# A change to a kernel

A Trainium2 kernel in raw Bass for eight cores. Each change is traced through the code before it is run; then its result is given, and at the end why.

## The inputs

From the reference program:

~~~python
kernel_name = 'mk_macaron_d1_jaxref_1024_02a5f0'
def setup_inputs(seed: int = 0):
    np.random.seed(seed)
    _w = jnp.asarray
    def _L0_attn_setup():
        import jax, jax.numpy as jnp
        import numpy as np
        D_MODEL = 1024
        N_HEADS = 16
        HEAD_DIM = D_MODEL // N_HEADS
        key = jax.random.key(seed)
        ks = jax.random.split(key, 9)
        B, T = (2, 2048)
        s = 1.0 / np.sqrt(D_MODEL)
        x = jax.random.normal(ks[0], (B, T, D_MODEL), dtype=jnp.float32)
        Wq = jax.random.uniform(ks[1], (D_MODEL, D_MODEL), jnp.float32, -s, s)
        bq = jax.random.uniform(ks[2], (D_MODEL,), jnp.float32, -s, s)
        Wk = jax.random.uniform(ks[3], (D_MODEL, D_MODEL), jnp.float32, -s, s)
        bk = jax.random.uniform(ks[4], (D_MODEL,), jnp.float32, -s, s)
        Wv = jax.random.uniform(ks[5], (D_MODEL, D_MODEL), jnp.float32, -s, s)
        bv = jax.random.uniform(ks[6], (D_MODEL,), jnp.float32, -s, s)
        Wp = jax.random.uniform(ks[7], (D_MODEL, D_MODEL), jnp.float32, -s, s)
        bp = jax.random.uniform(ks[8], (D_MODEL,), jnp.float32, -s, s)
        return {'x': x, 'Wq': Wq, 'bq': bq, 'Wk': Wk, 'bk': bk, 'Wv': Wv, 'bv': bv, 'Wp': Wp, 'bp': bp}
    _L0_attn_in = _L0_attn_setup()
    def _L0_ffn_setup():
        import jax, jax.numpy as jnp
        import numpy as np
        E = 8
        K = 2
        D = 1024
        B, N = (4, 4096)
        DC = 512
        key = jax.random.key(seed)
        ks = jax.random.split(key, 6)
        x = jax.random.normal(ks[0], (B, N, D), jnp.float32)
        cond = jax.random.normal(ks[1], (B, N, DC), jnp.float32)
        mask = jnp.ones((B, N), jnp.float32)
        W_shared = jax.random.normal(ks[2], (D, D), jnp.float32) * 0.02
        W_expert = jax.random.normal(ks[3], (D, D), jnp.float32) * 0.02
        W_gate = jax.random.normal(ks[4], (D, E - 1), jnp.float32) * 0.02
        bias = jnp.zeros((D,), jnp.float32)
        return dict(x=x, cond=cond, mask=mask, W_shared=W_shared, W_expert=W_expert, W_gate=W_gate, bias=bias)
    _L0_ffn_in = _L0_ffn_setup()
    _d = {
        "L0_attn_x": _L0_attn_in["x"],
        "L0_attn_Wq": _L0_attn_in["Wq"],
        "L0_attn_bq": _L0_attn_in["bq"],
        "L0_attn_Wk": _L0_attn_in["Wk"],
        "L0_attn_bk": _L0_attn_in["bk"],
        "L0_attn_Wv": _L0_attn_in["Wv"],
        "L0_attn_bv": _L0_attn_in["bv"],
        "L0_attn_Wp": _L0_attn_in["Wp"],
        "L0_attn_bp": _L0_attn_in["bp"],
        "L0_ffn_cond": _L0_ffn_in["cond"],
        "L0_ffn_mask": _L0_ffn_in["mask"],
        "L0_ffn_W_shared": _L0_ffn_in["W_shared"],
        "L0_ffn_W_expert": _L0_ffn_in["W_expert"],
        "L0_ffn_W_gate": _L0_ffn_in["W_gate"],
        "L0_ffn_bias": _L0_ffn_in["bias"],
    }
    _x0 = _d["L0_attn_x"]
    _d["L0_attn_x"] = jax.random.normal(jax.random.fold_in(jax.random.key(seed), 1), (16, 2048, 1024), dtype=_x0.dtype)
    del _x0
    return _d
~~~

## The kernel

This version passes the check below. Parts that the changes do not touch are left out, as marked.

~~~python
import contextlib
import numpy as np
import concourse.bass as bass
import concourse.mybir as mybir
from concourse.bass_utils import run_bass_kernel_spmd
F32 = mybir.dt.float32
BF16 = mybir.dt.bfloat16
AF = mybir.ActivationFunctionType
ALU = mybir.AluOpType
AX = mybir.AxisListType
D = 1024
SEQ = 2048
NSEQ = 2
NCHUNK = 8
NTILE = 32
DCN = 8
HPN = 8
EPS = 1e-5
SCALE = 0.125
BOUND = -0.55 * SCALE
NXA = 6
NXC = 8
NXN = 4
NQK = 4
NST = 6
QUADS = [(i // 4, i % 4, hp, j, i * HPN + hp) for i in range(NCHUNK) for hp in range(HPN)
         for j in range(0, 4 * (i % 4) + 4, 2)]
NQUAD = len(QUADS)
NUNIT = NCHUNK * HPN
START = [0] * (NUNIT + 1)
DIAG = [0] * (NQUAD + 1)
# ... lines 32 to 34 left out
LAG = 2
RING = 10240
LOC, PRED = [], []
# ... lines 38 to 47 left out
def is_end(k):
    return 0 <= k < NQUAD and k + 1 == START[QUADS[k][4] + 1]
def is_diag(k):
    return 0 <= k < NQUAD and DIAG[k + 1] > DIAG[k]
def k_off(c, j):
    return max(0, j - 4 * c) * 128
def ffn_order(l, i):
    out = []
    for t in range(4):
        for h in range(2):
            out.append(("f", l, 4 * i + t, h))
        if t:
            out.append(("sx", l, 4 * i + t - 1))
    out.append(("sx", l, 4 * i + 3))
    return out
def qkv_order(i):
    return ([("q", i, hp) for hp in range(HPN)] + [("k", i, hp) for hp in range(HPN)]
            + [("v", 4 * i + t, h) for t in range(4) for h in range(2)])
def a_order():
    o = []
    o += [("ld", n) for n in range(4)]
    o += [("wl", j) for j in range(NST)]
    o += [("st", n) for n in range(4)] + [("r", 0, 0)] + [("a", 0, n) for n in range(4)]
    for n in range(4):
        o.append(("t", 0, n))
    for dc in range(DCN):
        o += [("ws", dc), ("wl", 2 * dc + NST), ("wl", 2 * dc + 1 + NST)]
        if dc == 4:
            o += [("ld", 4), ("ld", 5)]
    o += [("ga", 0, 0), ("gb", 0, 0)] + ffn_order(0, 0)
    o += [("r", 1, 0)]
    for n in range(4):
        o += [("a", 1, n), ("t", 1, n)]
    o += [("ld", 6), ("ld", 7)]
    o += [("st", n) for n in range(4, 8)] + [("r", 0, 1)]
    for n in range(4, 8):
        o += [("a", 0, n), ("t", 0, n)]
    o += [("ga", 0, 1), ("gb", 0, 1)]
    cast = list(range(16, 48))
    for e in ffn_order(0, 1):
        o.append(e)
        if e[0] == "f":
            j = cast.pop(0)
            o += [("wc", j), ("wl", j + NST)]
    for i in range(NCHUNK):
        aux = {k: [] for k in range(24)}
        if i < 7:
            aux[1].append(("r", 1, i + 1))
            for t in range(4):
                aux[2 + t].append(("a", 1, 4 * i + 4 + t))
                aux[6 + t].append(("t", 1, 4 * i + 4 + t))
        if i < 6:
            for t in range(4):
                aux[4 + t].append(("ld", 4 * i + 8 + t))
                aux[8 + t].append(("st", 4 * i + 8 + t))
                aux[13 + t].append(("a", 0, 4 * i + 8 + t))
                aux[16 + t].append(("t", 0, 4 * i + 8 + t))
            aux[12].append(("r", 0, i + 2))
            aux[20].append(("ga", 0, i + 2))
            aux[22].append(("gb", 0, i + 2))
        for k, e in enumerate(qkv_order(i)):
            o.append(e)
            if cast:
                j = cast.pop(0)
                o += [("wc", j), ("wl", j + NST)]
            o += aux[k]
            if k == 9:
                o.append(("n", 0, i))
            if k == 17:
                o.append(("n", 1, i))
            if k == 19:
                o.append(("b1", i))
            if k == 21:
                o.append(("b2", i))
        if i < 6:
            o += ffn_order(0, i + 2)
    return o
def c_order():
    o = []
    for i in range(NCHUNK):
        before, after = [], []
        if i == 0:
            o += [("xl", t) for t in range(4)]
        if i:
            f = ffn_order(1, i - 1)
            half = len(f) // 2 if i == 7 else 0
            before, after = f[:half], f[half:]
            if i == 7:
                before = [("ga", 1, 6), ("gb", 1, 6)] + before
        if i in (0, 7):
            o += [("ol", i)]
        o += before
        for t in range(4):
            for h in range(2):
                o.append(("p", 4 * i + t, h))
                if 0 < i < 7 and t + h == 1:
                    o.append(("gb" if t else "ga", 1, i - 1))
        if i < 6:
            o += [("ol", i + 1)]
        rest = [("r", 2, i)] + [("a", 2, 4 * i + t) for t in range(4)]
        for e in after:
            o.append(e)
            if e[0] == "f" and rest:
                o.append(rest.pop(0))
        o += rest + [("t", 2, 4 * i + t) for t in range(4)]
        if i < 7:
            o += [("xl", 4 * i + 4 + t) for t in range(4)]
    return o + [("ga", 1, 7), ("gb", 1, 7)] + ffn_order(1, 7)
HEAVY = ("q", "k", "v", "f", "p")
def make_order():
    other = a_order() + c_order()
    out = []
    state = {"k": 0, "avail": 0, "acc": 0.0, "al": 0, "before": 0}
    def loads():
        u = state["al"]
        while u < NUNIT and START[u + 1] <= state["avail"] and START[PRED[u] + 1] <= max(0, state["k"] - LAG):
            out.append(("al", u))
            u += 1
        state["al"] = u
    def step():
        k = state["k"]
        state["k"] += 1
        out.append(("qd", k))
        v = k - LAG
        if is_end(v):
            out.append(("oe", QUADS[v][4]))
        if is_diag(k - 1):
            out.append(("mk", k - 1))
        loads()
        return [("bc", QUADS[v][4])] if is_end(v) else []
    heavy = [e[0] in HEAVY for e in other]
    first = other.index(("v", 3, 1))
    end = len(other) - 1
    left = 24
    while left:
        left -= heavy[end]
        end -= 1
    total = sum(heavy[first + 1:end + 1])
    p = hold = 0
    late = []
    def flush():
        nonlocal late
        out.extend(late)
        late = [("os", e[1]) for e in late if e[0] == "bc"]
    for n, e in enumerate(other):
        if e[0] == "ol":
            while ("os", HPN * e[1] + HPN - 1) not in out:
                if not late:
                    late = step()
                flush()
        out.append(e)
        if e[0] in HEAVY:
            flush()
        if e[0] == "v" and e[1] % 4 == 3 and e[2] == 1:
            state["avail"] = START[HPN * (e[1] // 4) + HPN]
            loads()
            hold, state["before"] = 3, START[HPN * (e[1] // 4)]
        if n > first and heavy[n]:
            p += 1
            hold -= 1
            todo = NQUAD - state["k"]
            rate = todo / max(1, total - p + 1)
            state["acc"] = min(state["acc"] + rate, 2.0)
            while state["acc"] >= 1 and state["k"] < state["avail"] and (
                    hold <= 0 or state["k"] < state["before"]):
                state["acc"] -= 1
                late += step()
    return out
ORDER = make_order()
SHARED = {}
for _e in ORDER:
    if _e[0] in ("t", "ga", "f", "q", "k", "v", "n", "b2", "bc", "p"):
        _m = len(SHARED)
        SHARED[_e] = (_m % 2, _m // 2)
XNUSE = {}
for _e in ORDER:
    if _e[0] == "a":
        XNUSE[_e] = len(XNUSE)
XNENTRY = {v: k for k, v in XNUSE.items()}
def qk_n(i, hp, is_k):
    return 16 * i + 8 * is_k + hp
def build_program():
    nc = bass.Bass("TRN2", target_bir_lowering=False)
    x_in = nc.dram_tensor("x", [NSEQ * SEQ, D], F32, kind="ExternalInput").ap()
    out = nc.dram_tensor("out", [NSEQ * SEQ, D], F32, kind="ExternalOutput").ap()
    wts = nc.dram_tensor("wts", [D, D], F32, kind="ExternalInput").ap()
    wte = nc.dram_tensor("wte", [D, D], F32, kind="ExternalInput").ap()
    wtq = nc.dram_tensor("wtq", [D, D], F32, kind="ExternalInput").ap()
    wtk = nc.dram_tensor("wtk", [D, D], F32, kind="ExternalInput").ap()
    wtv = nc.dram_tensor("wtv", [D, D], F32, kind="ExternalInput").ap()
    wtp = nc.dram_tensor("wtp", [D, D], F32, kind="ExternalInput").ap()
    wg = nc.dram_tensor("wg", [D, 7], F32, kind="ExternalInput").ap()
    b_q = nc.dram_tensor("b_q", [1, D], F32, kind="ExternalInput").ap()
    b_k = nc.dram_tensor("b_k", [1, D], F32, kind="ExternalInput").ap()
    b_v = nc.dram_tensor("b_v", [1, D], F32, kind="ExternalInput").ap()
    b_p = nc.dram_tensor("b_p", [1, D], F32, kind="ExternalInput").ap()
    b_f = nc.dram_tensor("b_f", [1, D], F32, kind="ExternalInput").ap()
    x1d = nc.dram_tensor("x1d", [NTILE, 128, D], F32, kind="Internal").ap()
    qd = nc.dram_tensor("qd", [NSEQ, HPN, 128, SEQ], BF16, kind="Internal").ap()
    kd = nc.dram_tensor("kd", [NSEQ, HPN, 128, SEQ], BF16, kind="Internal").ap()
    vd = nc.dram_tensor("vd", [NSEQ, HPN, 128, 16, 128], BF16, kind="Internal").ap()
    od = nc.dram_tensor("od", [NCHUNK, HPN, 128, 512], BF16, kind="Internal").ap()
    with contextlib.ExitStack() as st:
        def sb(name, shape, dt):
            return st.enter_context(nc.sbuf_tensor(name, shape, dt))
        def sem(name):
            return st.enter_context(nc.semaphore(name))
        WF = sb("WF", [128, DCN, D], BF16)
        WP = sb("WP", [128, DCN, D], BF16)
        WQKV = sb("WQKV", [128, 3, DCN, D], BF16)
        WGT = sb("WGT", [128, DCN, 7], BF16)
        WGS = sb("WGS", [128, DCN, 7], F32)
        BQ = sb("BQ", [128, DCN], F32)
        BK = sb("BK", [128, DCN], F32)
        BV = sb("BV", [128, D], BF16)
        BP = sb("BP", [128, D], BF16)
        BF = sb("BF", [128, D], BF16)
        TRI = sb("TRI", [128, 128], BF16)
        IDE = sb("IDE", [128, 128], BF16)
        ONES = sb("ONES", [128, 128], BF16)
        SEL = sb("SEL", [128, 2, 128], BF16)
        BD = sb("BD", [128, 2, 32], BF16)
        ATT = sb("ATT", [128, NST * 2 * D], BF16)
        PT = sb("PT", [128, 2, 4, 512], BF16)
        OS = sb("OS", [128, 2, 512], F32)
        DSB = sb("DSB", [128, 2, 512], BF16)
        LNR = sb("LNR", [128, 512], F32)
        RR = sb("RR", [128, 2, 512], F32)
        OTT = sb("OTT", [128, 2, 512], BF16)
        XC = sb("XC", [128, NXA, D], F32)
        XN = sb("XN", [128, NXN, D], BF16)
        XT1 = sb("XT1", [128, DCN, 512], BF16)
        XT2 = sb("XT2", [128, 2, DCN, 512], BF16)
        QKS = sb("QKS", [128, NQK, 512], BF16)
        SQ = sb("SQ", [128, 8, 512], BF16)
        VST = sb("VST", [128, 2, D], BF16)
        BNS = sb("BNS", [128, 2, 12], F32)
        MV = sb("MV", [128, 3, 2, 4, 2], F32)
        LV = sb("LV", [128, 3, 4], F32)
        RS = sb("RS", [128, 3, 2, 4], F32)
        GM = sb("GM", [128, 4], F32)
        GD = sb("GD", [128, 4, 8], F32)
        GE = sb("GE", [128, 4, 8], F32)
        G8 = sb("G8", [128, 4, 8], F32)
        GT = sb("GT", [128, 4], F32)
        GR = sb("GR", [128, 4], F32)
        GW = sb("GW", [128, 4, 2], F32)
        GG = sb("GG", [128, 4], F32)
        NQN = sb("NQN", [128, 2, NCHUNK], F32)
        NM = sb("NM", [128, 1], F32)
        NV = sb("NV", [128, 1], F32)
        DG = sb("DG", [128, 128], BF16)
        MB = sb("MB", [128, NCHUNK, 4, 2], F32)
        PS = st.enter_context(nc.psum_tensor("PS", [128, 8, 512], F32))
        S_BANK, O_BANK, D_BANK, SH_BANK = 0, 4, 5, 6
        OTC = WQKV[:, 0, :, :].rearrange("p c (b f) -> p b c f", b=2)
        XCC = WQKV[:, 1:3, :, :].bitcast(F32).rearrange("p a c f -> p (a c) f").rearrange(
            "p (n m) f -> p n (m f)", n=NXC)
        STG = ATT[:, :].bitcast(F32).rearrange("p (n f) -> p n f", n=NST)
        BST = XT2[:, :, :, :].bitcast(F32).rearrange("p a c f -> p (a c f)").rearrange("p (n f) -> p n f", n=4)
        def xtile(l, n):
            return XC[:, n % NXA, :] if l < 2 else XCC[:, n % NXC, :]
        def qtile(u):
            return ATT[:, LOC[u][0]:LOC[u][0] + 512]
        def ktile(u):
            return ATT[:, LOC[u][0] + 512:(LOC[u][0] + LOC[u][1] + 512) // 2]
        def vtile(u):
            return ATT[:, (LOC[u][0] + LOC[u][1] + 512) // 2:LOC[u][1]]
        def ptile(k):
            if k % 3 < 2:
                return PT[:, k % 3, :, :]
            return ATT[:, RING:RING + 2048].rearrange("p (a f) -> p a f", a=4)
        def sbank(e):
            return PS[:, SH_BANK + SHARED[e][0], :]
        g_c = sem("g_const")
        d_b = sem("d_bias")
        v_c = sem("v_const")
        d_wl = [sem("d_wl%d" % i) for i in range(NST)]
        d_xa = [sem("d_xa%d" % i) for i in range(NXA)]
        d_x1 = [sem("d_x1%d" % i) for i in range(NXA)]
        d_xc = [sem("d_xc%d" % i) for i in range(NXC)]
        d_o = [sem("d_o%d" % i) for i in range(NXC)]
        d_qk = [sem("d_qk%d" % i) for i in range(NQK)]
        d_v = [sem("d_v%d" % i) for i in range(2)]
# ... lines 332 to 339 left out
        v_ws = sem("v_wsum")
        v_s = [sem("v_stats%d" % l) for l in range(3)]
        v_a = [sem("v_apply%d" % l) for l in range(3)]
# ... lines 343 to 345 left out
        a_ch = sem("a_chain")
        a_wc = sem("a_wcast")
        a_r = [sem("a_rstd%d" % l) for l in range(3)]
# ... lines 349 to 353 left out
        g_ot = sem("g_ot")
        def filled(e, entry):
            b, m = SHARED[entry]
            e.wait_ge(p_sh[b], m + 1)
        def read_out(e, entry):
            b, m = SHARED[entry]
            e.wait_ge(r_sh[b], m + 1)
        def was_filled(instr, entry):
            instr.then_inc(p_sh[SHARED[entry][0]], 1)
        def was_read(instr, entry):
            instr.then_inc(r_sh[SHARED[entry][0]], 1)
        def gpsimd_program(e):
            n = 0
            def const(instr):
                nonlocal n
                instr.then_inc(g_c, 1)
                n += 1
                e.wait_ge(g_c, n)
# ... lines 372 to 390 left out
            for en in ORDER:
                if en[0] == "a" and en[1] != 1:
                    l, m = en[1], en[2]
                    e.wait_ge(v_c, V_CONST)
                    e.wait_ge(v_a[l], m + 1)
                    x = xtile(l, m)
                    e.tensor_tensor(x, x, BF[:, :], ALU.add).then_inc(g_b[l], 1)
                elif en[0] == "xl":
                    m = en[1]
                    e.wait_ge(d_xc[m % NXC], 16 * (m // NXC + 1))
                    x = xtile(2, m)
                    e.tensor_tensor(x, x, BP[:, :], ALU.add).then_inc(g_b[1], 1)
                elif en[0] in ("q", "k"):
                    m = qk_n(en[1], en[2], en[0] == "k")
# ... lines 405 to 417 left out
        G_CONST = 16
        V_CONST = 3
        def sync_program(e):
            with nc.allow_non_contiguous_dma(reason="small constants"):
                e.dma_start(out=BQ[:, :], in_=b_q.rearrange("o (c p) -> p (o c)", p=128)).then_inc(d_b, 16)
                e.dma_start(out=BK[:, :], in_=b_k.rearrange("o (c p) -> p (o c)", p=128)).then_inc(d_b, 16)
                e.dma_start(out=WGS[:, :, :], in_=wg.rearrange("(c p) g -> p c g", p=128)).then_inc(d_b, 16)
            e.dma_start(out=BST[:, 0, :], in_=b_v.broadcast_to([128, D])).then_inc(d_b, 16)
            e.dma_start(out=BST[:, 1, :], in_=b_p.broadcast_to([128, D])).then_inc(d_b, 16)
            e.dma_start(out=BST[:, 2, :], in_=b_f.broadcast_to([128, D])).then_inc(d_b, 16)
            for en in ORDER:
                if en[0] == "wl" and en[1] < 48:
                    j = en[1]
                    if j < 16:
                        src, dc = (wts, wte)[j % 2], j // 2
                    else:
                        src, dc = (wtq, wtk, wtv, wtp)[(j - 16) // 8], j % 8
                    if j >= NST:
                        if j - NST < 16:
                            e.wait_ge(v_ws, (j - NST) // 2 + 1)
                        else:
                            e.wait_ge(a_wc, j - NST - 15)
                    e.dma_start(out=STG[:, j % NST, :],
                                in_=src[dc * 128:(dc + 1) * 128, :]).then_inc(d_wl[j % NST], 16)
                elif en[0] == "ld":
                    m = en[1]
                    if m >= NXA:
                        e.wait_ge(d_x1[m % NXA], 16 * (m // NXA))
                        e.wait_ge(v_a[1], m - NXA + 1)
                    e.dma_start(out=XC[:, m % NXA, :],
                                in_=x_in[m * 128:(m + 1) * 128, :]).then_inc(d_xa[m % NXA], 16)
                elif en[0] == "sx":
# ... lines 450 to 452 left out
                    if l == 0:
                        e.dma_start(out=x1d[m], in_=XC[:, m % NXA, :]).then_inc(d_x1[m % NXA], 16)
                    else:
                        e.dma_start(out=out[m * 128:(m + 1) * 128, :],
                                    in_=XCC[:, m % NXC, :]).then_inc(d_o[m % NXC], 16)
                elif en[0] in ("q", "k"):
                    i, hp = en[1], en[2]
                    m = qk_n(i, hp, en[0] == "k")
                    dst = qd if en[0] == "q" else kd
                    read_out(e, en)
                    e.dma_start(out=dst[i // 4, hp, :, (i % 4) * 512:(i % 4 + 1) * 512],
# ... lines 464 to 470 left out
                elif en[0] == "al":
# ... lines 472 to 484 left out
                    w = (c + 1) * 512
                    e.dma_start(out=qtile(u), in_=qd[s, hp, :, c * 512:w]).then_inc(d_al[u % 4], 16)
                    e.dma_start(out=ktile(u), in_=kd[s, hp, :, 0:w]).then_inc(d_al[u % 4], 16)
                    e.dma_start(out=vtile(u).rearrange("p (j f) -> p j f", f=128),
                                in_=vd[s, hp, :, 0:4 * c + 4, :]).then_inc(d_al[u % 4], 16)
                elif en[0] == "os":
                    u = en[1]
                    e.wait_ge(g_ot, u + 1)
                    e.dma_start(out=od[u // HPN, u % HPN], in_=OTT[:, u % 2, :]).then_inc(d_os[u % 2], 16)
                elif en[0] == "ol":
# ... lines 495 to 498 left out
                    filled(e, ("v", NTILE - 1, 1))
                    if i >= 2:
                        filled(e, ("p", 4 * (i - 2) + 3, 1))
                    e.dma_start(out=OTC[:, i % 2, :, :],
                                in_=od[i].rearrange("h p f -> p h f")).then_inc(d_ol[i % 2], 16)
                elif en[0] == "xl":
                    m = en[1]
                    filled(e, ("v", NTILE - 1, 1))
                    e.wait_ge(d_x1[m % NXA], 16 * (m // NXA + 1))
                    if m >= NXC:
                        e.wait_ge(d_o[m % NXC], 16 * (m // NXC))
                    e.dma_start(out=XCC[:, m % NXC, :], in_=x1d[m]).then_inc(d_xc[m % NXC], 16)
            for b in range(NXC):
                e.wait_ge(d_o[b], 16 * (NTILE // NXC))
        def tensor_program(e):
            e.wait_ge(g_c, G_CONST)
            e.wait_ge(v_c, V_CONST)
            def bank_free(en):
                b, m = SHARED[en]
                if m:
                    e.wait_ge(r_sh[b], m)
# ... lines 520 to 559 left out
            for en in ORDER:
# ... lines 561 to 567 left out
                elif kind == "t":
                    l, n = en[1], en[2]
                    r = XNUSE[("a", l, n)] % NXN
                    bank_free(en)
                    e.wait_ge(v_a[l], n + 1)
                    pv = sbank(en).bitcast(BF16)
                    for dc in range(DCN):
# ... lines 575 to 588 left out
                elif kind == "f":
                    l, n, h = en[1], en[2], en[3]
                    i, t = divmod(n, 4)
                    x = XT1 if l == 0 else XT2[:, i % 2, :, :]
                    if l == 0 and n == 0 and h == 0:
                        e.wait_ge(v_ws, DCN)
                    bank_free(en)
                    for dc in range(DCN):
                        m = e.matmul(sbank(en), x[:, dc, t * 128:(t + 1) * 128],
                                     WF[:, dc, h * 512:(h + 1) * 512], start=(dc == 0), stop=(dc == DCN - 1))
                    was_filled(m, en)
                elif kind in ("q", "k"):
                    i, hp = en[1], en[2]
                    w = kind == "k"
                    if i == 0 and hp == 0:
                        e.wait_ge(a_wc, 16 if w else 8)
                    bank_free(en)
                    if hp == 0:
# ... lines 607 to 642 left out
                elif kind == "p":
                    n, h = en[1], en[2]
                    i, t = divmod(n, 4)
                    if t == 0 and h == 0:
                        e.wait_ge(d_ol[i % 2], 16 * (i // 2 + 1))
                    if n == 0 and h == 0:
                        e.wait_ge(a_wc, 32)
                    bank_free(en)
                    for hp in range(HPN):
                        m = e.matmul(sbank(en), OTC[:, i % 2, hp, t * 128:(t + 1) * 128],
                                     WP[:, hp, h * 512:(h + 1) * 512], start=(hp == 0), stop=(hp == HPN - 1))
                    was_filled(m, en)
        def vector_program(e):
            nch = 0
            def step(instr):
                nonlocal nch
                instr.then_inc(v_ch, 1)
                nch += 1
                e.wait_ge(v_ch, nch)
            def stats(l, n):
                i, t = divmod(n, 4)
                x = xtile(l, n)
                e.bn_stats(BNS[:, n % 2, 0:6], x[:, 0:512])
                step(e.bn_stats(BNS[:, n % 2, 6:12], x[:, 512:1024]))
                e.bn_aggr(MV[:, l, i % 2, t, :], BNS[:, n % 2, :]).then_inc(v_s[l], 1)
            e.wait_ge(d_b, 16 * 6)
            e.tensor_copy(BV[:, :], BST[:, 0, :])
            e.tensor_copy(BP[:, :], BST[:, 1, :])
            e.tensor_scalar_mul(BF[:, :], BST[:, 2, :], 0.5).then_inc(v_c, 1)
            e.tensor_copy(WGT[:, :, :], WGS[:, :, :]).then_inc(v_c, 1)
            e.memset(PS[:, D_BANK, :], 0.0).then_inc(v_c, 1)
            for en in ORDER:
                kind = en[0]
                if kind == "st":
                    n = en[1]
                    e.wait_ge(d_xa[n % NXA], 16 * (n // NXA + 1))
                    stats(0, n)
                elif kind == "ws":
                    dc = en[1]
                    for j in (2 * dc, 2 * dc + 1):
                        e.wait_ge(d_wl[j % NST], 16 * (j // NST + 1))
                    e.tensor_tensor(WF[:, dc, :], STG[:, (2 * dc) % NST, :], STG[:, (2 * dc + 1) % NST, :],
                                    ALU.add).then_inc(v_ws, 1)
                elif kind == "a":
                    l, n = en[1], en[2]
                    i, t = divmod(n, 4)
                    r = XNUSE[en]
                    e.wait_ge(a_r[l], i + 1)
                    if r >= NXN:
                        filled(e, ("t",) + XNENTRY[r - NXN][1:])
                    e.tensor_scalar(XN[:, r % NXN, :], xtile(l, n), MV[:, l, i % 2, t, 0:1],
                                    RS[:, l, i % 2, t:t + 1], ALU.subtract, ALU.mult).then_inc(v_a[l], 1)
                elif kind == "t":
                    l, n = en[1], en[2]
# ... lines 697 to 781 left out
                elif kind == "oe":
# ... lines 783 to 787 left out
                    e.tensor_copy(OS[:, u % 2, :], PS[:, O_BANK, :])
                    e.tensor_copy(DSB[:, u % 2, :], PS[:, D_BANK, :]).then_inc(v_oe, 1)
                elif kind == "p":
                    n, h = en[1], en[2]
# ... lines 792 to 798 left out
        def scalar_program(e):
            nch = 0
            for en in ORDER:
                kind = en[0]
                if kind == "wc":
                    j = en[1]
                    w, dc = divmod(j - 16, 8)
                    dst = WP[:, dc, :] if w == 3 else WQKV[:, w, dc, :]
                    e.wait_ge(d_wl[j % NST], 16 * (j // NST + 1))
                    e.copy(dst, STG[:, j % NST, :]).then_inc(a_wc, 1)
                elif kind == "r":
                    l, i = en[1], en[2]
                    e.wait_ge(v_s[l], 4 * i + 4)
                    e.activation(LV[:, l, :], MV[:, l, i % 2, :, 1:2].rearrange("p t o -> p (t o)"),
                                 AF.Ln, bias=EPSC).then_inc(a_ch, 1)
                    nch += 1
                    e.wait_ge(a_ch, nch)
                    e.activation(RS[:, l, i % 2, :], LV[:, l, :], AF.Exp, scale=-0.5).then_inc(a_r[l], 1)
                elif kind == "ga":
                    read_out(e, en)
                    e.activation(GE[:, :, 0:7], GD[:, :, 0:7], AF.Exp).then_inc(a_ge, 1)
                elif kind == "qd" and en[1] < NQUAD:
                    k = en[1]
# ... lines 822 to 824 left out
                    for m in range(2):
                        off = k_off(c, j + m)
                        e.wait_ge(p_qk, 2 * k + m + 1)
                        if k > LAG:
                            e.wait_ge(p_pv, k - LAG)
                        e.activation(ptile(k)[:, 2 * m:2 * m + 2, off:512],
                                     PS[:, S_BANK + 2 * m:S_BANK + 2 * m + 2, off:512], AF.Exp,
                                     bias=MB[:, u // HPN, hp % 4, hp // 4:hp // 4 + 1], scale=SCALE).then_inc(a_ex, 1)
                elif kind == "bc":
                    u = en[1]
# ... lines 835 to 839 left out
                    if u >= 2:
                        e.wait_ge(g_ot, u - 1)
                    e.activation(RR[:, u % 2, :], LNR[:, :], AF.Exp, scale=-1.0).then_inc(a_rc, 1)
        EPSC = EPS
        with nc.Block() as block:
# ... lines 845 to 850 left out
_NC_CACHE = {}
def _get_nc():
    if "nc" not in _NC_CACHE:
        _NC_CACHE["nc"] = build_program()
    return _NC_CACHE["nc"]
# ... lines 856 to 876 left out
def kernel(**inputs):
    return run_sharded(inputs["L0_attn_x"], inputs)
~~~

## The check

Each version is built for the chip and then run in the instruction-level simulator with its race detector on. The run must end, and the outputs must be finite and agree with the reference within bounds. A version can fail by a data race, a semaphore race, a deadlock, NaN or inf, wrong values, a read of memory that it has not written, or a refusal by the build. The simulator fills memory that was never written with NaN and refuses most reads of bytes that still belong to an earlier tile. The race detector takes semaphore waits and drains, with what follows from them, as order. Queue order serves between TensorE's matmuls and transposes, except in the row-tile case below; on another engine it does not order a compute instruction's write after an earlier compute instruction's read, whatever the distance. It also counts as data races, when nothing orders them, two engines on one PSUM bank and 32-partition quadrant, reads included; two matmuls from different row tiles of one tiling mode into one bank and quadrant; and two Pool instructions in which different Q7 cores both read or both write the same 16 partitions, the cores being counted from each operand's start partition. A wait on an engine's compute instruction covers its earlier compute instructions. Most reads of SBUF or PSUM bytes last written under another tensor's name are refused, padding included.

## Change 1, to the kernel above

~~~diff
--- before.py
+++ after.py
@@ -19,7 +19,7 @@
 SCALE = 0.125
 BOUND = -0.55 * SCALE
 NXA = 6
-NXC = 8
+NXC = 12
 NXN = 4
 NQK = 4
 NST = 6
@@ -64,52 +64,65 @@
     return ([("q", i, hp) for hp in range(HPN)] + [("k", i, hp) for hp in range(HPN)]
             + [("v", 4 * i + t, h) for t in range(4) for h in range(2)])
 def a_order():
-    o = []
-    o += [("ld", n) for n in range(4)]
-    o += [("wl", j) for j in range(NST)]
-    o += [("st", n) for n in range(4)] + [("r", 0, 0)] + [("a", 0, n) for n in range(4)]
+    o = [("ld", n) for n in range(4)] + [("wl", 0), ("wl", 1), ("bl", 0)] + [("wl", j) for j in range(2, NST)]
+    o += [("st", n) for n in range(4)] + [("r", 0, 0)]
     for n in range(4):
-        o.append(("t", 0, n))
-    for dc in range(DCN):
-        o += [("ws", dc), ("wl", 2 * dc + NST), ("wl", 2 * dc + 1 + NST)]
-        if dc == 4:
-            o += [("ld", 4), ("ld", 5)]
-    o += [("ga", 0, 0), ("gb", 0, 0)] + ffn_order(0, 0)
-    o += [("r", 1, 0)]
+        o += [("a", 0, n), ("t", 0, n)]
+    for m in range(4):
+        o += [("ws", m), ("wl", 2 * m + NST), ("wl", 2 * m + 1 + NST)]
+    o += [("ga", 0, 0), ("gb", 0, 0)]
     for n in range(4):
-        o += [("a", 1, n), ("t", 1, n)]
-    o += [("ld", 6), ("ld", 7)]
-    o += [("st", n) for n in range(4, 8)] + [("r", 0, 1)]
-    for n in range(4, 8):
-        o += [("a", 0, n), ("t", 0, n)]
-    o += [("ga", 0, 1), ("gb", 0, 1)]
+        o += [("f", 0, n, 0), ("ws", 4 + n), ("wl", 2 * n + 8 + NST), ("wl", 2 * n + 9 + NST)]
+        if n == 1:
+            o += [("ld", m) for m in range(4, 8)] + [("bl", 1)]
+    o += [("bc2", 0)]
     cast = list(range(16, 48))
-    for e in ffn_order(0, 1):
-        o.append(e)
-        if e[0] == "f":
+    def one_cast():
+        if cast:
             j = cast.pop(0)
-            o += [("wc", j), ("wl", j + NST)]
+            o.extend([("wc", j), ("wl", j + NST)])
+    for n in range(4):
+        o += [("f", 0, n, 1), ("rt", 1, n)]
+        one_cast()
+        if n:
+            o += [("a", 1, n - 1), ("t", 1, n - 1), ("sx", 0, n - 1)]
+    o += [("a", 1, 3), ("t", 1, 3), ("sx", 0, 3)]
+    for j in range(4):
+        one_cast()
     for i in range(NCHUNK):
         aux = {k: [] for k in range(24)}
+        b = 8 if i == 0 else 1
+        if i == 0:
+            for t in range(4):
+                aux[t].append(("st", 4 + t))
+                aux[4 + t] += [("a", 0, 4 + t), ("t", 0, 4 + t)]
+            aux[3].append(("r", 0, 1))
+            aux[7] += [("ga", 0, 1), ("gb", 0, 1)]
+            for e in ffn_order(0, 1):
+                aux[7].append(e)
         if i < 7:
-            aux[1].append(("r", 1, i + 1))
+            aux[b].append(("r", 1, i + 1))
             for t in range(4):
-                aux[2 + t].append(("a", 1, 4 * i + 4 + t))
-                aux[6 + t].append(("t", 1, 4 * i + 4 + t))
+                aux[b + 1 + t].append(("a", 1, 4 * i + 4 + t))
+                aux[b + (3 if i == 0 else 5) + t].append(("t", 1, 4 * i + 4 + t))
         if i < 6:
+            c = 2 if i == 0 else 0
             for t in range(4):
                 aux[4 + t].append(("ld", 4 * i + 8 + t))
                 aux[8 + t].append(("st", 4 * i + 8 + t))
-                aux[13 + t].append(("a", 0, 4 * i + 8 + t))
-                aux[16 + t].append(("t", 0, 4 * i + 8 + t))
+                aux[13 + c + t].append(("a", 0, 4 * i + 8 + t))
+                aux[16 + c + t].append(("t", 0, 4 * i + 8 + t))
             aux[12].append(("r", 0, i + 2))
-            aux[20].append(("ga", 0, i + 2))
-            aux[22].append(("gb", 0, i + 2))
+            aux[20 + c].append(("ga", 0, i + 2))
+            aux[22 + c // 2].append(("gb", 0, i + 2))
+        if i == 7:
+            aux[4].append(("ol", 0))
+            for t in range(6):
+                aux[6 + 2 * t].append(("xl", t))
+                aux[9 + 2 * t if t < 4 else 23].append(("xb", t))
         for k, e in enumerate(qkv_order(i)):
             o.append(e)
-            if cast:
-                j = cast.pop(0)
-                o += [("wc", j), ("wl", j + NST)]
+            one_cast()
             o += aux[k]
             if k == 9:
                 o.append(("n", 0, i))
@@ -125,34 +138,46 @@
 def c_order():
     o = []
     for i in range(NCHUNK):
-        before, after = [], []
-        if i == 0:
-            o += [("xl", t) for t in range(4)]
-        if i:
-            f = ffn_order(1, i - 1)
-            half = len(f) // 2 if i == 7 else 0
-            before, after = f[:half], f[half:]
-            if i == 7:
-                before = [("ga", 1, 6), ("gb", 1, 6)] + before
-        if i in (0, 7):
-            o += [("ol", i)]
-        o += before
-        for t in range(4):
-            for h in range(2):
-                o.append(("p", 4 * i + t, h))
-                if 0 < i < 7 and t + h == 1:
-                    o.append(("gb" if t else "ga", 1, i - 1))
-        if i < 6:
-            o += [("ol", i + 1)]
-        rest = [("r", 2, i)] + [("a", 2, 4 * i + t) for t in range(4)]
-        for e in after:
-            o.append(e)
-            if e[0] == "f" and rest:
-                o.append(rest.pop(0))
-        o += rest + [("t", 2, 4 * i + t) for t in range(4)]
+        fs = ffn_order(1, i - 1) if i else []
         if i < 7:
-            o += [("xl", 4 * i + 4 + t) for t in range(4)]
-    return o + [("ga", 1, 7), ("gb", 1, 7)] + ffn_order(1, 7)
+            o += [("xl", n) for n in range(max(6, 4 * i + 4), 4 * i + 8)]
+            for t in range(4):
+                for h in range(2):
+                    o.append(("p", 4 * i + t, h))
+                    if i and t + h == 1:
+                        o.append(("gb" if t else "ga", 1, i - 1))
+            if i < 6:
+                o += [("ol", i + 1)]
+            rest = [[("r", 2, i)]] + [[("a", 2, 4 * i + t)] for t in range(4)]
+            for e in fs:
+                o.append(e)
+                if e[0] == "f" and rest:
+                    o += rest.pop(0)
+            for e in rest:
+                o += e
+            o += [("t", 2, 4 * i + t) for t in range(4)]
+            o += [("xb", n) for n in range(max(6, 4 * i + 4) if i else 4, 4 * i + 8)]
+        else:
+            o += [("ga", 1, 6), ("gb", 1, 6), ("ol", 7)]
+            half = fs.index(("f", 1, 26, 0))
+            o += fs[:half]
+            for t in range(4):
+                o.append(("p", 28 + t, 0))
+                if t:
+                    o.append(("a", 2, 27 + t))
+                o += [("p", 28 + t, 1), ("rt", 2, 28 + t)]
+                if t:
+                    o.append(("t", 2, 27 + t))
+            for e in fs[half:]:
+                o.append(e)
+                if e == ("f", 1, 26, 0):
+                    o.append(("a", 2, 31))
+                if e == ("f", 1, 26, 1):
+                    o.append(("t", 2, 31))
+                if e == ("f", 1, 27, 0):
+                    o.append(("ga", 1, 7))
+            o += [("gb", 1, 7)] + ffn_order(1, 7)
+    return o
 HEAVY = ("q", "k", "v", "f", "p")
 def make_order():
     other = a_order() + c_order()
@@ -224,6 +249,15 @@
     if _e[0] == "a":
         XNUSE[_e] = len(XNUSE)
 XNENTRY = {v: k for k, v in XNUSE.items()}
+RCOUNT = {}
+_n = [0, 0, 0]
+for _e in ORDER:
+    if _e[0] in ("r", "rt"):
+        _n[_e[1]] += 1
+        for _t in range(4) if _e[0] == "r" else [_e[2]]:
+            RCOUNT[_e[1], 4 * _e[2] + _t if _e[0] == "r" else _t] = _n[_e[1]]
+def x_home(n):
+    return (n, 0) if n < 8 else ((n - 8) % NXA, (n - 8) // NXA + 1)
 def qk_n(i, hp, is_k):
     return 16 * i + 8 * is_k + hp
 def build_program():
@@ -300,13 +334,18 @@
         MB = sb("MB", [128, NCHUNK, 4, 2], F32)
         PS = st.enter_context(nc.psum_tensor("PS", [128, 8, 512], F32))
         S_BANK, O_BANK, D_BANK, SH_BANK = 0, 4, 5, 6
-        OTC = WQKV[:, 0, :, :].rearrange("p c (b f) -> p b c f", b=2)
         XCC = WQKV[:, 1:3, :, :].bitcast(F32).rearrange("p a c f -> p (a c) f").rearrange(
-            "p (n m) f -> p n (m f)", n=NXC)
+            "p (n m) f -> p n (m f)", n=8)
+        XP = PT[:, :, :, :].bitcast(F32).rearrange("p a b f -> p a (b f)")
         STG = ATT[:, :].bitcast(F32).rearrange("p (n f) -> p n f", n=NST)
         BST = XT2[:, :, :, :].bitcast(F32).rearrange("p a c f -> p (a c f)").rearrange("p (n f) -> p n f", n=4)
         def xtile(l, n):
-            return XC[:, n % NXA, :] if l < 2 else XCC[:, n % NXC, :]
+            b = x_home(n)[0] if l < 2 else n % NXC
+            if b < NXA:
+                return XC[:, b, :]
+            return XP[:, b - NXA, :] if l < 2 else XCC[:, b - NXA, :]
+        def otc(i):
+            return XT1[:, :, :] if i % 2 == 0 else WQKV[:, 0, :, 0:512]
         def qtile(u):
             return ATT[:, LOC[u][0]:LOC[u][0] + 512]
         def ktile(u):
@@ -321,10 +360,12 @@
             return PS[:, SH_BANK + SHARED[e][0], :]
         g_c = sem("g_const")
         d_b = sem("d_bias")
+        d_g = sem("d_gate")
+        d_f = sem("d_ffbias")
         v_c = sem("v_const")
         d_wl = [sem("d_wl%d" % i) for i in range(NST)]
-        d_xa = [sem("d_xa%d" % i) for i in range(NXA)]
-        d_x1 = [sem("d_x1%d" % i) for i in range(NXA)]
+        d_xa = [sem("d_xa%d" % i) for i in range(8)]
+        d_x1 = [sem("d_x1%d" % i) for i in range(8)]
         d_xc = [sem("d_xc%d" % i) for i in range(NXC)]
         d_o = [sem("d_o%d" % i) for i in range(NXC)]
         d_qk = [sem("d_qk%d" % i) for i in range(NQK)]
@@ -391,12 +432,13 @@
             for en in ORDER:
                 if en[0] == "a" and en[1] != 1:
                     l, m = en[1], en[2]
-                    e.wait_ge(v_c, V_CONST)
+                    e.wait_ge(v_c, 3)
                     e.wait_ge(v_a[l], m + 1)
                     x = xtile(l, m)
                     e.tensor_tensor(x, x, BF[:, :], ALU.add).then_inc(g_b[l], 1)
-                elif en[0] == "xl":
+                elif en[0] == "xb":
                     m = en[1]
+                    e.wait_ge(v_c, V_CONST)
                     e.wait_ge(d_xc[m % NXC], 16 * (m // NXC + 1))
                     x = xtile(2, m)
                     e.tensor_tensor(x, x, BP[:, :], ALU.add).then_inc(g_b[1], 1)
@@ -416,45 +458,52 @@
                     e.tensor_tensor(OTT[:, u % 2, :], OS[:, u % 2, :], RR[:, u % 2, :],
                                     ALU.mult).then_inc(g_ot, 1)
         G_CONST = 16
-        V_CONST = 3
+        V_CONST = 4
         def sync_program(e):
-            with nc.allow_non_contiguous_dma(reason="small constants"):
-                e.dma_start(out=BQ[:, :], in_=b_q.rearrange("o (c p) -> p (o c)", p=128)).then_inc(d_b, 16)
-                e.dma_start(out=BK[:, :], in_=b_k.rearrange("o (c p) -> p (o c)", p=128)).then_inc(d_b, 16)
-                e.dma_start(out=WGS[:, :, :], in_=wg.rearrange("(c p) g -> p c g", p=128)).then_inc(d_b, 16)
-            e.dma_start(out=BST[:, 0, :], in_=b_v.broadcast_to([128, D])).then_inc(d_b, 16)
-            e.dma_start(out=BST[:, 1, :], in_=b_p.broadcast_to([128, D])).then_inc(d_b, 16)
-            e.dma_start(out=BST[:, 2, :], in_=b_f.broadcast_to([128, D])).then_inc(d_b, 16)
             for en in ORDER:
                 if en[0] == "wl" and en[1] < 48:
                     j = en[1]
                     if j < 16:
-                        src, dc = (wts, wte)[j % 2], j // 2
+                        h, m = divmod(j // 2, 4)
+                        src = (wts, wte)[j % 2].rearrange("(c p) o -> p c o", p=128)[
+                            :, 2 * m:2 * m + 2, h * 512:(h + 1) * 512]
+                        dst = STG[:, j % NST, :].rearrange("p (c f) -> p c f", c=2)
                     else:
-                        src, dc = (wtq, wtk, wtv, wtp)[(j - 16) // 8], j % 8
+                        dc = j % 8
+                        src = (wtq, wtk, wtv, wtp)[(j - 16) // 8][dc * 128:(dc + 1) * 128, :]
+                        dst = STG[:, j % NST, :]
                     if j >= NST:
                         if j - NST < 16:
                             e.wait_ge(v_ws, (j - NST) // 2 + 1)
                         else:
                             e.wait_ge(a_wc, j - NST - 15)
-                    e.dma_start(out=STG[:, j % NST, :],
-                                in_=src[dc * 128:(dc + 1) * 128, :]).then_inc(d_wl[j % NST], 16)
+                    e.dma_start(out=dst, in_=src).then_inc(d_wl[j % NST], 16)
+                elif en[0] == "bl":
+                    with nc.allow_non_contiguous_dma(reason="small constants"):
+                        if en[1] == 0:
+                            e.dma_start(out=WGS[:, :, :], in_=wg.rearrange("(c p) g -> p c g", p=128)).then_inc(d_g, 16)
+                            e.dma_start(out=BST[:, 2, :], in_=b_f.broadcast_to([128, D])).then_inc(d_f, 16)
+                        else:
+                            e.dma_start(out=BST[:, 0, :], in_=b_v.broadcast_to([128, D])).then_inc(d_b, 16)
+                            e.dma_start(out=BST[:, 1, :], in_=b_p.broadcast_to([128, D])).then_inc(d_b, 16)
+                            e.dma_start(out=BQ[:, :], in_=b_q.rearrange("o (c p) -> p (o c)", p=128)).then_inc(d_b, 16)
+                            e.dma_start(out=BK[:, :], in_=b_k.rearrange("o (c p) -> p (o c)", p=128)).then_inc(d_b, 16)
                 elif en[0] == "ld":
                     m = en[1]
-                    if m >= NXA:
-                        e.wait_ge(d_x1[m % NXA], 16 * (m // NXA))
-                        e.wait_ge(v_a[1], m - NXA + 1)
-                    e.dma_start(out=XC[:, m % NXA, :],
-                                in_=x_in[m * 128:(m + 1) * 128, :]).then_inc(d_xa[m % NXA], 16)
+                    b, use = x_home(m)
+                    if use:
+                        e.wait_ge(d_x1[b], 16 * use)
+                        e.wait_ge(v_a[1], (m - 8 if use == 1 else m - NXA) + 1)
+                    e.dma_start(out=xtile(0, m), in_=x_in[m * 128:(m + 1) * 128, :]).then_inc(d_xa[b], 16)
                 elif en[0] == "sx":
                     l, m = en[1], en[2]
                     read_out(e, ("f", l, m, 0))
                     read_out(e, ("f", l, m, 1))
                     if l == 0:
-                        e.dma_start(out=x1d[m], in_=XC[:, m % NXA, :]).then_inc(d_x1[m % NXA], 16)
+                        e.dma_start(out=x1d[m], in_=xtile(0, m)).then_inc(d_x1[x_home(m)[0]], 16)
                     else:
                         e.dma_start(out=out[m * 128:(m + 1) * 128, :],
-                                    in_=XCC[:, m % NXC, :]).then_inc(d_o[m % NXC], 16)
+                                    in_=xtile(2, m)).then_inc(d_o[m % NXC], 16)
                 elif en[0] in ("q", "k"):
                     i, hp = en[1], en[2]
                     m = qk_n(i, hp, en[0] == "k")
@@ -496,23 +545,29 @@
                     u = i * HPN + HPN - 1
                     e.wait_ge(d_os[u % 2], 16 * (u // 2 + 1))
                     e.wait_ge(d_os[(u - 1) % 2], 16 * ((u - 1) // 2 + 1))
-                    filled(e, ("v", NTILE - 1, 1))
                     if i >= 2:
                         filled(e, ("p", 4 * (i - 2) + 3, 1))
-                    e.dma_start(out=OTC[:, i % 2, :, :],
+                    else:
+                        filled(e, ("v", NTILE - 1, 1) if i else ("f", 0, NTILE - 1, 1))
+                    e.dma_start(out=otc(i),
                                 in_=od[i].rearrange("h p f -> p h f")).then_inc(d_ol[i % 2], 16)
                 elif en[0] == "xl":
                     m = en[1]
-                    filled(e, ("v", NTILE - 1, 1))
-                    e.wait_ge(d_x1[m % NXA], 16 * (m // NXA + 1))
-                    if m >= NXC:
+                    b, use = x_home(m)
+                    e.wait_ge(d_x1[b], 16 * (use + 1))
+                    if m < NXA:
+                        e.wait_ge(d_x1[m], 16 * 5)
+                        e.wait_ge(v_a[1], NTILE)
+                    elif m < NXC:
+                        filled(e, ("v", NTILE - 1, 1))
+                    else:
                         e.wait_ge(d_o[m % NXC], 16 * (m // NXC))
-                    e.dma_start(out=XCC[:, m % NXC, :], in_=x1d[m]).then_inc(d_xc[m % NXC], 16)
+                    e.dma_start(out=xtile(2, m), in_=x1d[m]).then_inc(d_xc[m % NXC], 16)
             for b in range(NXC):
-                e.wait_ge(d_o[b], 16 * (NTILE // NXC))
+                e.wait_ge(d_o[b], 16 * ((NTILE - 1 - b) // NXC + 1))
         def tensor_program(e):
             e.wait_ge(g_c, G_CONST)
-            e.wait_ge(v_c, V_CONST)
+            e.wait_ge(v_c, 2)
             def bank_free(en):
                 b, m = SHARED[en]
                 if m:
@@ -590,8 +645,8 @@
                     l, n, h = en[1], en[2], en[3]
                     i, t = divmod(n, 4)
                     x = XT1 if l == 0 else XT2[:, i % 2, :, :]
-                    if l == 0 and n == 0 and h == 0:
-                        e.wait_ge(v_ws, DCN)
+                    if l == 0 and n == 0:
+                        e.wait_ge(v_ws, 4 * h + 4)
                     bank_free(en)
                     for dc in range(DCN):
                         m = e.matmul(sbank(en), x[:, dc, t * 128:(t + 1) * 128],
@@ -649,7 +704,7 @@
                         e.wait_ge(a_wc, 32)
                     bank_free(en)
                     for hp in range(HPN):
-                        m = e.matmul(sbank(en), OTC[:, i % 2, hp, t * 128:(t + 1) * 128],
+                        m = e.matmul(sbank(en), otc(i)[:, hp, t * 128:(t + 1) * 128],
                                      WP[:, hp, h * 512:(h + 1) * 512], start=(hp == 0), stop=(hp == HPN - 1))
                     was_filled(m, en)
         def vector_program(e):
@@ -665,29 +720,35 @@
                 e.bn_stats(BNS[:, n % 2, 0:6], x[:, 0:512])
                 step(e.bn_stats(BNS[:, n % 2, 6:12], x[:, 512:1024]))
                 e.bn_aggr(MV[:, l, i % 2, t, :], BNS[:, n % 2, :]).then_inc(v_s[l], 1)
-            e.wait_ge(d_b, 16 * 6)
-            e.tensor_copy(BV[:, :], BST[:, 0, :])
-            e.tensor_copy(BP[:, :], BST[:, 1, :])
+            e.memset(PS[:, D_BANK, :], 0.0).then_inc(v_c, 1)
+            e.wait_ge(d_g, 16)
+            e.tensor_copy(WGT[:, :, :], WGS[:, :, :]).then_inc(v_c, 1)
+            e.wait_ge(d_f, 16)
             e.tensor_scalar_mul(BF[:, :], BST[:, 2, :], 0.5).then_inc(v_c, 1)
-            e.tensor_copy(WGT[:, :, :], WGS[:, :, :]).then_inc(v_c, 1)
-            e.memset(PS[:, D_BANK, :], 0.0).then_inc(v_c, 1)
             for en in ORDER:
                 kind = en[0]
                 if kind == "st":
                     n = en[1]
-                    e.wait_ge(d_xa[n % NXA], 16 * (n // NXA + 1))
+                    e.wait_ge(d_xa[x_home(n)[0]], 16 * (x_home(n)[1] + 1))
                     stats(0, n)
+                elif kind == "bc2":
+                    e.wait_ge(d_b, 16 * 4)
+                    e.tensor_copy(BV[:, :], BST[:, 0, :])
+                    e.tensor_copy(BP[:, :], BST[:, 1, :]).then_inc(v_c, 1)
                 elif kind == "ws":
-                    dc = en[1]
-                    for j in (2 * dc, 2 * dc + 1):
+                    h, m = divmod(en[1], 4)
+                    a, b = 2 * en[1], 2 * en[1] + 1
+                    for j in (a, b):
                         e.wait_ge(d_wl[j % NST], 16 * (j // NST + 1))
-                    e.tensor_tensor(WF[:, dc, :], STG[:, (2 * dc) % NST, :], STG[:, (2 * dc + 1) % NST, :],
+                    e.tensor_tensor(WF[:, 2 * m:2 * m + 2, h * 512:(h + 1) * 512],
+                                    STG[:, a % NST, :].rearrange("p (c f) -> p c f", c=2),
+                                    STG[:, b % NST, :].rearrange("p (c f) -> p c f", c=2),
                                     ALU.add).then_inc(v_ws, 1)
                 elif kind == "a":
                     l, n = en[1], en[2]
                     i, t = divmod(n, 4)
                     r = XNUSE[en]
-                    e.wait_ge(a_r[l], i + 1)
+                    e.wait_ge(a_r[l], RCOUNT[l, n])
                     if r >= NXN:
                         filled(e, ("t",) + XNENTRY[r - NXN][1:])
                     e.tensor_scalar(XN[:, r % NXN, :], xtile(l, n), MV[:, l, i % 2, t, 0:1],
@@ -814,6 +875,15 @@
                     nch += 1
                     e.wait_ge(a_ch, nch)
                     e.activation(RS[:, l, i % 2, :], LV[:, l, :], AF.Exp, scale=-0.5).then_inc(a_r[l], 1)
+                elif kind == "rt":
+                    l, n = en[1], en[2]
+                    i, t = divmod(n, 4)
+                    e.wait_ge(v_s[l], n + 1)
+                    e.activation(LV[:, l, t:t + 1], MV[:, l, i % 2, t, 1:2],
+                                 AF.Ln, bias=EPSC).then_inc(a_ch, 1)
+                    nch += 1
+                    e.wait_ge(a_ch, nch)
+                    e.activation(RS[:, l, i % 2, t:t + 1], LV[:, l, t:t + 1], AF.Exp, scale=-0.5).then_inc(a_r[l], 1)
                 elif kind == "ga":
                     read_out(e, en)
                     e.activation(GE[:, :, 0:7], GD[:, :, 0:7], AF.Exp).then_inc(a_ge, 1)
@@ -825,6 +895,10 @@
                     for m in range(2):
                         off = k_off(c, j + m)
                         e.wait_ge(p_qk, 2 * k + m + 1)
+                        if k == 0:
+                            e.wait_ge(v_a[1], 8)
+                            e.wait_ge(d_x1[6], 16)
+                            e.wait_ge(d_x1[7], 16)
                         if k > LAG:
                             e.wait_ge(p_pv, k - LAG)
                         e.activation(ptile(k)[:, 2 * m:2 * m + 2, off:512],
~~~

### Trace

1. Hunks, in order.
 - `NXC` 8→12.
 - `a_order` rebuilt: new entries `bl`, `bc2`, `rt`, `xb`; `ol 0` and `xl 0..5` move into chunk 7 of the QKV phase.
 - `c_order` rebuilt; `xl` (load) and `xb` (add of BP) are now separate entries.
 - `RCOUNT` and `x_home` added.
 - `XP` is an fp32 view of PT; OTC becomes `otc` over XT1 and WQKV; `xtile` follows `x_home`.
 - Semaphores `d_g`, `d_f` added; `d_xa`, `d_x1` grow to 8.
 - gpsimd: the `xl` branch becomes `xb`.
 - sync: half-width expert loads, `bl`, new waits on `ld`, `xl`, `ol`.
 - tensor: `v_ws` and `v_c` thresholds.
 - vector: constants reordered, `bc2`, `ws` by halves, `RCOUNT`.
 - scalar: `rt`, and three waits at quad 0.

2. Homes of the layer 0/1 tiles. Tiles 0..7 take homes 0..7; tile 8 takes (0,1), tile 14 (0,2), tile 26 (0,4), tile 31 (5,4). `ld 8` waits `d_x1[0]`≥16 and `v_a[1]`≥1; `ld 14` waits 32 and `m - NXA + 1`=9, which is tile 8's apply; `ld 31` waits `d_x1[5]`≥64 and 26. Homes 0..5 each see 1+4=5 stores, so `16 * 5` in `xl` is the final count. This closes.

3. XP over PT. PT is [128,2,4,512] bf16, 8192 bytes per partition, so two 1024-wide fp32 tiles fit. Does quad 0 overwrite tiles 6 and 7 too early? At k=0 the scalar engine waits `v_a[1]`≥8, `d_x1[6]`≥16 and `d_x1[7]`≥16, covering the layer-1 apply and the stores. Quad 1 comes later on the same engine, after those waits. Whether the unprinted gpsimd constants touch PT cannot be seen.

4. Expert weights. Load j covers half h=(j//2)//4 and row pair m. For j=6, slot 0, the wait is `v_ws`≥1, the sum that read slots 0 and 1. For j=15 it is `v_ws`≥5. `("f",0,0,0)` waits 4 and `("f",0,0,1)` waits 8, while sums 4..7 write columns 512..1023, which the h=0 matmuls do not read. Source and destination are both [128,2,512]. Closed.

5. Constants. The vector engine raises `v_c` in the order memset, WGT, BF, then BP at `bc2`. Tensor waits 2, so the cleared D bank and WGT are ready; gpsimd waits 3 before BF and 4 before BP. `bl 1` writes BST 0 and 1, which lie in XT2[0]; `bc2` reads them before chunk 0's layer-1 transposes, and `stats` waits (`step`) lie between on the vector queue if the unprinted f evacuation uses them.

6. `RCOUNT` for l=1: `rt` gives 1..4 to tiles 0..3, then `r 1 1` gives 5 to tiles 4..7. For l=2, `r` gives 1..7 to chunks 0..6 and `rt` gives 8..11 to tiles 28..31. Each `rt` waits `v_s[l]`≥n+1, and LV columns are separate. Closed.

7. `otc(0)` is XT1, loaded after `("f",0,31,1)` is filled, the last layer-0 matmul. `otc(1)` lies in the Q weights and waits `("v",31,1)`. `ol 2` waits `("p",3,1)`. `xl 12` waits `d_o[0]`≥16, raised by `sx 1 0` in phase i=1, ahead of `xl 12` in phase i=2. For these waits the sync queue finds each signal's cause earlier in ORDER.

8. Emission of `xb`. In `a_order`, i=7:
 `for t in range(6):` ... `aux[9 + 2 * t if t < 4 else 23].append(("xb", t))`.
 This puts xb 0,1,2,3 at k=9,11,13,15 and xb 4 and xb 5 both at k=23. `qkv_order` has 8+8+8=24 entries, so aux[23] is emitted.
 In `c_order`, i=0:
 `o += [("xb", n) for n in range(max(6, 4 * i + 4) if i else 4, 4 * i + 8)]`.
 The conditional is the first argument; with i=0 it is 4, so the range is 4..7. The matching `xl` line uses `max(6, 4)`=6 and emits only 6, 7. For i=1 the xb range is 8..11, as it should be.
 So is xb 4 issued twice? `make_order` does `out.append(e)` for each element with no removal of repeats. Yes: xb 4 and xb 5 appear twice each in ORDER.

9. What the second xb 4 does. The gpsimd branch waits `v_c`≥4 and `d_xc[4]`≥16, both already true, then runs `e.tensor_tensor(x, x, BP[:, :], ALU.add).then_inc(g_b[1], 1)` on XC[:,4]. Tile 4 thus has BP added twice, as has tile 5. BP entries are uniform within ±1/32, not zero, so the values are off too.

10. Is the second xb 4 ordered after the first? Both are Pool instructions reading and writing the same tile, and Pool queue order does not order a write after an earlier read. Pool waits in between are those of `a 2 0..3` (`v_a[2]`≥1..4) and any `bc`. The applies depend on projections of tiles 0..3, which need the first four adds, not the fifth. A `bc` wait might cover it indirectly, but only eight heavy entries lie between. This pair is a probable race, not yet a certain one.

11. The count of `g_b[1]`. Only `xb` raises it. Issue order is 0,1,2,3,4,5,4,5,6,7,8,..., so counts 7 and 8 come from the repeats, and tile 6 is the ninth increment. The projection evacuation of tile n must wait for its BP add; those vector lines are left out, but in the earlier kernel the adds came in tile order with one increment each, so n+1 is the natural threshold. Under it the evacuation of `("p",4,0)` waits 5, met by the first xb 4, and updates XC[:,4] while the second xb 4 may still read and write it: a race. `("p",6,0)` waits 7, met by the second xb 4, and touches tile 6 without xb 6's completion: another. From tile 6 onward every threshold comes two adds early.

12. Does something else order these? The entries after the repeat at the end of phase 0 are `xl 8..11` and `p 4..`, with no printed wait on the later `g_b[1]` counts. Whether distance on a fast schedule hides it does not matter, since on Pool the detector counts waits and drains, with what follows from them, not distance. No deadlock follows: 34 increments exceed every threshold.

13. Verdict. The earlier places hold on the printed lines. The duplicate xb 4 and xb 5 are certain in ORDER, and leave Pool adds and vector updates of the same XC and XCC tiles unordered. The detector should meet that before any comparison; if it did not, the double bias would give wrong values. A data race in the projection phase is forecast.

Verdict before the run: it fails with a data race (chance of passing: 4 in 100).

### Result

The version failed with a data race.

~~~text
RaceCondition: Single-core race (core 0)
READ(XC) without proper synchronization with prior op WRITE(XC) which is Pool instruction #232, but this READ is only synchronized with Pool instructions through #231.
Prior Instruction I-18556 :  PL TensorTensor out=[dt.float32@XC_set+4096:[[6144, 128], [1, 1024]]] in=[dt.float32@XC_set+4096:[[6144, 128], [1, 1024]], dt.bfloat16@BP_set:[[1024, 128], [1, 1024]]] op=AluOpType.add  update:S[g_biasp]++1
Current Instruction I-18582 :  PL TensorTensor out=[dt.float32@XC_set+4096:[[6144, 128], [1, 1024]]] in=[dt.float32@XC_set+4096:[[6144, 128], [1, 1024]], dt.bfloat16@BP_set:[[1024, 128], [1, 1024]]] op=AluOpType.add  update:S[g_biasp]++1
~~~

## Trying a fix

Steps 8 to 10 found this fault. Offset 4096 in rows of 6144 elements is `XC` slot 4, so I-18556 (Pool #232) and I-18582 are the two issues of `xb` 4. The repair starts the phase-0 `xb` range at 6, matching `xl`, which also removes the repeated `xb` 5.

~~~diff
--- before.py
+++ after.py
@@ -157,5 +157,5 @@
                 o += e
             o += [("t", 2, 4 * i + t) for t in range(4)]
-            o += [("xb", n) for n in range(max(6, 4 * i + 4) if i else 4, 4 * i + 8)]
+            o += [("xb", n) for n in range(max(6, 4 * i + 4), 4 * i + 8)]
         else:
             o += [("ga", 1, 6), ("gb", 1, 6), ("ol", 7)]
~~~

Every tile now gets one `xb`, in tile order, so `g_b[1]` reaches n+1 with tile n's add and ends at 32, which likely suits the left-out projection waits. `xb` is not in `HEAVY`, so no other entry of `ORDER` moves. The main risk is a second fault hidden behind the stop, in the reuse of the twelve slots, in `otc` or in the reordered last chunk; the printed waits there appear complete. Chance of passing: 77 in 100.

The patched version passed the check.

The pass confirms that the repeated `xb` entries caused the race and that no second fault hid behind it; the patched version was not run on a chip. The patch cures the fault, adds no wait, and gives up nothing of the change: `xb` 4 and 5 stay early, in chunk 7. The printed code shows another place to mend, the `xb` line of `a_order`, but with that `xb` 4 and 5 would not stay early. That the left-out projection waits suit tile order was a guess, consistent with the pass.

## Why change 1 failed

The check's rule decides: semaphore waits and drains order two accesses, and Pool queue order does not. The `xb` branch waits for `v_c` and `d_xc`, neither raised by an earlier add. Before the change each tile had one `xl` entry, which served both load and add, so no add of BP met another on its tile. On a chip the code's own arithmetic would do harm: BP, which is not zero, enters two tiles twice.

The trace in hindsight. The forecast was right, by the right cause. Step 8 decided it, by comparing the two `xb` ranges and noticing that `out.append(e)` keeps repeats. Step 10 called the pair "a probable race, not yet a certain one"; the message makes it certain for tile 4. The step cites a write after an earlier read, while the message reports a read after a write; queue order serves for neither on Pool. Its list of the Pool waits in between leaves out `v_c` in the `a` branch and the waits of the first `xb` 5 on `v_c` and `d_xc[5]`. The first `xb` 4 raises none of these, so its conclusion stands. Steps 2, 3 and 12 hold in the numbers recomputed: 5 stores for each of homes 0..5, 8192 bytes for PT, and 34 increments (32 + 2).

Step 11 rests on the left-out vector lines and a guessed n+1 threshold. The message reports neither of its pairs, so those races stay open. The doubled bias of step 9 follows from the printed code; no values were reported.

To carry over. When a load-and-add entry is split and part of the sequence moves into another phase of a schedule, list the indices emitted by each phase for each entry kind and confirm that every index appears exactly once, boundary conditionals included.
